# A change to a kernel

A Trainium2 kernel in Tile. Each change is traced through the code before it is run; then its result is given, and at the end why.

## The inputs

The reference program's inputs, by name, type and shape:

~~~text
x: float32 [2, 2048, 512]
ctx_768: float32 [2, 128, 384]
g_xattn: float32 [2]
g_ffn: float32 [2]
L0_xattn_Wq: float32 [512, 512]
L0_xattn_bq: float32 [512]
L0_xattn_Wkv: float32 [1024, 384]
L0_xattn_bkv: float32 [1024]
L0_xattn_Wo: float32 [512, 512]
L0_xattn_bo: float32 [512]
L0_ffn_w_router: float32 [512]
L0_ffn_W_qkv: float32 [1536, 512]
L0_ffn_W_out: float32 [512, 512]
L0_ffn_g1: float32 [512]
L0_ffn_g2: float32 [512]
L0_ffn_W1: float32 [1365, 512]
L0_ffn_W2: float32 [1365, 512]
L0_ffn_W3: float32 [512, 1365]
L1_xattn_Wq: float32 [512, 1024]
L1_xattn_Wk: float32 [384, 1024]
L1_xattn_Wv: float32 [384, 1024]
L1_xattn_Wo: float32 [1024, 512]
L1_xattn_bo: float32 [512]
L1_ffn_w1: float32 [2048, 512]
L1_ffn_conv_w: float32 [2048, 1, 3]
L1_ffn_conv_b: float32 [2048]
L1_ffn_w2: float32 [512, 2048]
~~~

## The kernel

This version passes the check below. Parts that the changes do not touch are left out, as marked.

~~~python
import math
from contextlib import ExitStack
import concourse.bass as bass
import concourse.tile as tile
from concourse import mybir
from concourse.bass import ds, ts
from concourse.masks import make_causal_mask, make_identity
from concourse._compat import with_exitstack
F32 = mybir.dt.float32
BF16 = mybir.dt.bfloat16
AF = mybir.ActivationFunctionType
ALU = mybir.AluOpType
AX = mybir.AxisListType
PSUM = bass.MemoryType.PSUM
P = 128
B, S, D = 2, 2048, 512
NT = B * S // P
TPB = S // P
BLK = 512
TB = BLK // P
NBLK = S // BLK
DC = D // P
M = 128
CC = 384 // P
H = 16
CAP = 256
# ... lines 27 to 29 left out
HC = HID // P
# ... lines 31 to 35 left out
def flamingo_kernel(ctx: ExitStack, tc: tile.TileContext, a: dict, out: bass.AP):
    nc = tc.nc
    const = ctx.enter_context(tc.tile_pool(name="const", bufs=1))
    small = ctx.enter_context(tc.tile_pool(name="small", bufs=4))
    def psum_pool(stack, name, bufs):
        return stack.enter_context(tc.tile_pool(name=name, bufs=bufs, space=PSUM))
    ident = const.tile([P, P], F32, name="ident")
    make_identity(nc, ident)
    identb = const.tile([P, P], BF16, name="identb")
    nc.vector.tensor_copy(identb, ident)
# ... lines 46 to 71 left out
    def ln_stats(tiles, name):
        n = len(tiles)
        st = small.tile([P, n, 6], F32, name=name + "_st", tag="ln_st")
        mv = small.tile([P, n, 2], F32, name=name + "_mv", tag="ln_mv")
        for i, t in enumerate(tiles):
# ... lines 77 to 83 left out
    def transpose_block(pool_ps, tag, tiles, evac):
        for d in range(DC):
            pt = pool_ps.tile([P, BLK], F32, name="ptr", tag=tag)
            for i, t in enumerate(tiles):
                nc.tensor.transpose(pt[:, ts(i, P)], t[:, ts(d, P)], ident)
            evac(d, pt)
    def softmax_rows(sc, n, width, pool, rowpool, out_tile):
        nmx = rowpool.tile([P, n], F32, name="nmx", tag=f"nmx{n}")
        nc.vector.tensor_reduce(nmx, sc, AX.X, ALU.max, negate=True)
        den = rowpool.tile([P, n], F32, name="den", tag=f"den{n}")
        for h in range(n):
            nc.scalar.activation(
                out_tile[:, h, :],
                sc[:, h, :],
                AF.Exp,
                bias=nmx[:, h : h + 1],
# ... lines 100 to 109 left out
    class CrossWeights:
        def __init__(self, L, nE, bias, g, st, side):
            self.L, self.nE, self.bias, self.g = L, nE, bias, g
            E = nE * P
            w = st.enter_context(tc.tile_pool(name=L + "w", bufs=1, side=side))
            self.wq = w.tile([P, DC, E], F32, name=L + "wq")
            self.wo = w.tile([P, nE, D], F32, name=L + "wo")
            self.bo = w.tile([P, D], F32, name=L + "bo")
            self.kT = w.tile([P, B, nE, M], F32, name=L + "kT")
            self.v = w.tile([P, B, E], F32, name=L + "v")
            if bias:
                self.bq = w.tile([P, nE], F32, name=L + "bq")
                self.bk = w.tile([P, nE], F32, name=L + "bk")
        def load_context(self, st, side):
            L, E = self.L, self.nE * P
            wkv = st.enter_context(tc.tile_pool(name=L + "wkv", bufs=1, side=side))
            self.ctxT = wkv.tile([P, CC, B * M], F32, name=L + "ctxT")
# ... lines 127 to 132 left out
            if self.bias:
                self.bv = wkv.tile([P, E], F32, name=L + "bv")
                nc.sync.dma_start(out=self.bv, in_=a[L + "bv"].partition_broadcast(P))
        def load_rest(self):
            L = self.L
# ... lines 138 to 140 left out
        def keys_values(self, mm):
            nE, bias = self.nE, self.bias
            for e in range(nE):
                pk = mm([P, B * M], "pk")
# ... lines 145 to 153 left out
                if bias:
# ... lines 155 to 160 left out
            for b in range(B):
                for n in range(nE * P // 512):
                    pv = mm([P, 512], "pv")
                    for c in range(CC):
                        nc.tensor.matmul(
                            pv,
                            self.ctxT[:, c, ts(b, M)],
# ... lines 168 to 172 left out
                    if bias:
                        nc.vector.tensor_tensor(to, pv, self.bv[:, ts(n, 512)], ALU.add)
                    else:
                        nc.scalar.copy(to, pv)
                    yield
    def cross_attention(
        W, act, hold, ps_mm, ps_sc, ps_o, row, xnT_bufs, ahead, rows_of, after_block, beside,
        after_units=lambda: None,
    ):
        L, nE, bias = W.L, W.nE, W.bias
        E = nE * P
        dh = E // H
        hpc = P // dh
        cpg = 4 // hpc
        scale = 1.0 / math.sqrt(dh)
# ... lines 188 to 202 stand in the diff
                e = grp * cpg + c
                pq = ps_mm.tile([P, BLK], F32, name="pq", tag="mm")
                for d in range(DC):
                    nc.tensor.matmul(
                        pq,
                        W.wq[:, d, ts(e, P)],
                        xnT[:, d, :],
                        start=(d == 0),
                        stop=(d == DC - 1),
                    )
                if bias:
                    nc.scalar.activation(
                        qT[c], pq, AF.Identity, scale=scale, bias=W.bq[:, e : e + 1]
                    )
                else:
                    nc.scalar.activation(qT[c], pq, AF.Copy, scale=scale)
            return qT
        def scores(b, qT, e):
            sc = [ps_sc.tile([P, TB, M], F32, name="sc", tag="sc") for _ in range(hpc)]
            for t in range(TB):
                for h in range(hpc):
                    r = slice(h * dh, (h + 1) * dh)
                    nc.tensor.matmul(
                        sc[h][:, t, :],
                        qT[e % cpg][r, ts(t, P)],
                        W.kT[r, b, e, :],
                        start=True,
                        stop=True,
# ... lines 231 to 237 stand in the diff
            tp = ps_o.tile([P, TB, P], F32, name="tp", tag="o")
            for t in range(TB):
                nc.tensor.transpose(tp[:, t, :], A[:, t, :], ident)
            nc.vector.tensor_copy(AT, tp.rearrange("p t n -> p (t n)"))
        def values(b, AT, OT, grp):
            for c in range(cpg):
                po = ps_o.tile([P, BLK], F32, name="po", tag="o")
                for h in range(hpc):
                    hd = grp * 4 + c * hpc + h
                    nc.tensor.matmul(
                        po[h * dh : (h + 1) * dh, :],
                        W.v[:, b, ts(hd, dh)],
                        AT[c * hpc + h],
                        start=True,
                        stop=True,
                    )
                OT.append(hold.tile([P, BLK], F32, name="OT", tag="OT", bufs=nE + cpg))
                nc.scalar.copy(OT[-1], po)
        def back(n, residual, OT):
# ... lines 257 to 262 stand in the diff
                    nc.tensor.matmul(
                        pp,
                        OT[e][:, ts(i, P)],
                        W.wo[:, e, :],
                        start=(e == 0),
                        stop=(e == nE - 1),
                    )
                    if e == nE // 2 - 1:
                        yield
                nc.vector.scalar_tensor_tensor(t, pp, W.g, t, ALU.mult, ALU.add)
                if i == TB - 1:
                    after_block(n, tiles)
# ... lines 275 to 314 stand in the diff
    score = selp.tile([P, NT], F32, name="score")
    xs = [selp.tile([P, D], F32, name=f"xs{i}") for i in range(4)]
    x1_d = [dramp.tile([S, D], F32, name=f"x1_d{b}") for b in range(B)]
    x_d = [dramp.tile([S, D], F32, name=f"x_d{b}") for b in range(B)]
    idx = selp.tile([P, 4], mybir.dt.uint32, name="idx")
    place = selp.tile([P, TPB, 2], BF16, name="place")
    for k, pat in ((0, [[1, TPB]]), (1, [[0, TPB]])):
# ... lines 322 to 331 left out
    s2 = ExitStack()
    keepp = s2.enter_context(tc.tile_pool(name="keepp", bufs=1))
    g1 = keepp.tile([P, DC], F32, name="g1")
    g2 = keepp.tile([P, DC], F32, name="g2")
# ... lines 336 to 343 left out
    def selected_pools(st):
        return (
            st.enter_context(tc.tile_pool(name="sel_act", bufs=1)),
            st.enter_context(tc.tile_pool(name="sel_row", bufs=4)),
        )
    def rms_rows(tiles, gcol, dst, mm, pool, r=None):
        hn = [pool.tile([P, D], F32, name="hn", tag="hn", bufs=2) for _ in tiles]
        if r is None:
            ss = keepp.tile([P, 2], F32, name="rms_ss", tag="rms_ss", bufs=2)
            for i, t in enumerate(tiles):
# ... lines 354 to 356 left out
        for i, t in enumerate(tiles):
            nc.vector.tensor_scalar(hn[i], t, r[:, i : i + 1], None, ALU.mult)
        yield
        for d in range(0, DC, 2):
            pt = mm([P, 2, CAP], "ptr")
            for k in range(2):
                for i, t in enumerate(hn):
                    nc.tensor.transpose(pt[:, k, ts(i, P)], t[:, ts(d + k, P)], ident)
            for k in range(2):
                nc.vector.tensor_scalar(
                    dst[:, d + k, :], pt[:, k, :], gcol[:, d + k : d + k + 1], None, ALU.mult
                )
            yield
    def selected_attention(b, mm, sc_tile, o_tile, together, pools, bufs):
        pool, row = pools
        rows = xs[2 * b : 2 * b + 2]
        wv = pool.tile([P, DC, D], F32, name="wv2", tag="wvo", bufs=1)
        nc.sync.dma_start(out=wv, in_=row_tiles(a["WqkvT"])[:, :, ds(2 * D, D)])
        def load_qk(c):
            w = pool.tile([P, DC, 2, P], F32, name="wqk", tag="wqk", bufs=bufs)
# ... lines 377 to 381 left out
        wqk = load_qk(0)
        mv, rstd = ln_stats(rows, f"lns{b}")
        yield
        for i, t in enumerate(rows):
# ... lines 386 to 391 left out
        def wide(name):
            return keepp.tile([P, DC, CAP], F32, name=name, tag="wide", bufs=2)
        hT = wide("hT")
        yield from rms_rows(rows, g1, hT, mm, pool, r)
        v2 = pool.tile([P, 2, D], F32, name="v2", tag="v2", bufs=1)
        for i in range(2):
            pv = mm([P, D], "pv2")
            for d in range(DC):
                nc.tensor.matmul(
                    pv, hT[:, d, ts(i, P)], wv[:, d, :], start=(d == 0), stop=(d == DC - 1)
                )
            nc.scalar.copy(v2[:, i, :], pv)
            yield
        wout = pool.tile([P, DC, D], F32, name="wout", tag="wvo", bufs=1)
        nc.sync.dma_start(out=wout, in_=row_tiles(a["WoutT"]))
        OT = wide("OT2")
        def queries_keys(c):
            nonlocal wqk
            qk = []
            for k, name in enumerate(("qc", "kc")):
                pt = mm([P, CAP], name)
                for d in range(DC):
                    nc.tensor.matmul(
                        pt, wqk[:, d, k, :], hT[:, d, :], start=(d == 0), stop=(d == DC - 1)
                    )
                qk.append(pool.tile([P, CAP], F32, name=name, tag=name, bufs=bufs))
                if name == "qc":
# ... lines 419 to 425 stand in the diff
        def probabilities(qc, kc):
            A = pool.tile([P, 4, 3, P], F32, name="A2", tag="A2", bufs=bufs)
            m3 = row.tile([P, 4, 3], F32, name="m3", tag="m3")
            den = row.tile([P, 4, 2], F32, name="den2", tag="den2")
            rden = row.tile([P, 4, 2], F32, name="rden2", tag="rden2")
            for h0 in range(0, 4, together):
                heads = range(h0, h0 + together)
                sc = {h: sc_tile([P, 3, P], "sc2") for h in heads}
                for k, nk in ((0, 1), (1, 2)):
                    for h in heads:
                        r = slice(32 * h, 32 * h + 32)
                        nc.tensor.matmul(
                            sc[h][:, k : k + nk, :],
                            qc[r, ts(k, P)],
                            kc[r, 0 : nk * P],
                            start=True,
                            stop=True,
                        )
                for h in heads:
                    nc.vector.tensor_tensor(A[:, h], sc[h], mask, ALU.add)
                    nc.vector.tensor_reduce(m3[:, h, :], A[:, h], AX.X, ALU.max, negate=True)
                    nc.vector.tensor_tensor(
                        m3[:, h, 1:2], m3[:, h, 1:2], m3[:, h, 2:3], ALU.min
                    )
                    for k, nk in ((0, 1), (1, 2)):
                        nc.scalar.activation(
                            A[:, h, k : k + nk, :],
                            A[:, h, k : k + nk, :],
                            AF.Exp,
                            bias=m3[:, h, k : k + 1],
                            accum_out=den[:, h, k : k + 1],
                        )
                yield
            nc.vector.reciprocal(rden, den)
            for k, to in ((0, A[:, :, 0, :]), (1, A[:, :, 1, :]), (1, A[:, :, 2, :])):
                nc.gpsimd.tensor_tensor(
                    to, to, rden[:, :, k : k + 1].to_broadcast([P, 4, P]), ALU.mult
                )
            return A
        def values(A, c):
            AT = pool.tile([P, 3, 4, P], F32, name="AT2", tag="AT2", bufs=bufs)
            for k in range(3):
                tp = o_tile([P, 4, P], "tp2")
# ... lines 469 to 475 stand in the diff
                    nc.tensor.matmul(
                        po[32 * h : 32 * h + 32, cols],
                        v2[:, kt, ts(c * 4 + h, 32)],
                        AT[:, k, h, :],
                        start=(k < 2),
                        stop=(k != 1),
                    )
            nc.scalar.copy(OT[:, c, :], po)
            yield
# ... lines 485 to 495 stand in the diff
        if behind:
            yield from values(*behind)
        for i in range(2):
            xa[2 * b + i] = keepp.tile([P, D], F32, name="xa", tag="xa", bufs=2)
        for i, t in enumerate(rows):
            pp = mm([P, D], "pp2")
            for c in range(DC):
                nc.tensor.matmul(
                    pp,
                    OT[:, c, ts(i, P)],
                    wout[:, c, :],
                    start=(c == 0),
                    stop=(c == DC - 1),
                )
            nc.scalar.copy(xa[2 * b + i], pp)
# ... lines 511 to 513 left out
        yield from rms_rows(rows, g2, h2T[b], mm, pool)
    AHEAD = 3
    def feed_forward(b, ps_acc, mm, work):
        w13, gT = {}, {}
        acc = [ps_acc.tile([P, D], F32, name=f"acc{i}", tag=f"acc{i}") for i in range(2)]
        def load(f):
            n = min(P, DFF - f * P)
            w1c = wst.tile([P, DC, P], F32, name="w1c", tag="w1c")
# ... lines 522 to 524 left out
            w2c = wst.tile([P, DC, P], F32, name="w2c", tag="w2c")
# ... lines 526 to 543 left out
        for f in range(NF):
            n = min(P, DFF - f * P)
            pu, pw = mm([P, CAP], "pu"), mm([P, CAP], "pw")
            for pt, wt in ((pu, w13[f][0]), (pw, w13[f][1])):
                for d in range(DC):
                    nc.tensor.matmul(
                        pt[:n, :],
# ... lines 551 to 553 left out
                        stop=(d == DC - 1),
                    )
            su = fact.tile([P, CAP], F32, name="su", tag="su")
            nc.scalar.activation(su[:n, :], pu[:n, :], AF.Silu)
            gT[f] = fact.tile([P, CAP], F32, name="gT", tag="gT")
# ... lines 559 to 563 left out
            for w, n in work:
                for _ in range(n):
                    next(w, None)
        down(NF - 1)
        for w, _ in work:
            for _ in w:
                pass
# ... lines 571 to 583 left out
    def raw_pools(st):
        return (
            st.enter_context(tc.tile_pool(name="raw4", bufs=8)),
            st.enter_context(tc.tile_pool(name="tmp4", bufs=2)),
        )
    def ternary(k, mm, raw, tmp):
# ... lines 590 to 592 left out
        for n in range(8):
# ... lines 594 to 603 left out
            wr.append(t)
# ... lines 605 to 608 left out
        tot = mm([P, 8], "wtot")
# ... lines 610 to 616 left out
        for n in range(8):
            q = tmp.tile([P, half], F32, name="wq", tag="wq")
            nc.scalar.activation(q, wr[n], AF.Copy, scale=sw, bias=RND)
# ... lines 620 to 628 left out
                    in_=to.rearrange("p (i m) -> p i m", i=2),
                )
            if n % 2 == 1:
                yield
    router_stack = ExitStack()
# ... lines 634 to 640 stand in the diff
        nc.gpsimd.iota(
            iota_r,
            pattern=[[1, CAP]],
            base=0,
            channel_multiplier=0,
            allow_small_or_imprecise_dtypes=True,
        )
        w_sum = rp.tile([P, 1], F32, name="w_sum")
        onesb = rp.tile([P, 32], BF16, name="onesb")
        nc.gpsimd.memset(onesb, 1.0)
        pick = rp.tile([P, 4], F32, name="pick")
# ... lines 652 to 661 left out
        after = rp.tile([P, P], F32, name="after")
# ... lines 663 to 670 left out
            channel_multiplier=-1,
        )
        def load_x(n, queue=nc.sync):
            if n < B * NBLK:
                for t in range(n * TB, (n + 1) * TB):
# ... lines 676 to 684 stand in the diff
            b, blk = divmod(n, NBLK)
            t0 = n * TB
            st = small.tile([P, TB, 6], F32, name="ln2_st", tag="ln_st")
            mv = small.tile([P, TB, 2], F32, name="ln2_mv", tag="ln_mv")
            dot = rp.tile([P, TB], F32, name="dot", tag="dot", bufs=2)
            for i in range(TB):
                t = x[t0 + i]
                nc.vector.bn_stats(st[:, i, :], t)
                nc.vector.bn_aggr(mv[:, i, :], st[:, i, :])
                yield
                ws = rp.tile([P, D], F32, name="ws2", tag="ws2", bufs=1)
                nc.vector.scalar_tensor_tensor(
                    ws, t, 1.0, w_router, ALU.mult, ALU.mult, accum_out=dot[:, i : i + 1]
                )
                nc.sync.dma_start(
                    out=x1_d[b][ts(t0 + i - b * TPB, P), :], in_=t
                )
                yield
            rstd = rsqrt(TB, mv[:, :, 1], 1.0, 1e-5, small, "ln2_rstd")
            shift, keep_mul, keep_add = [
                rp.tile([P, TB], F32, name=k, tag=k, bufs=2)
                for k in ("shift", "keep_mul", "keep_add")
            ]
            nc.vector.scalar_tensor_tensor(shift, mv[:, :, 0], -1.0, rstd, ALU.mult, ALU.mult)
            nc.vector.tensor_tensor(dot, dot, rstd, ALU.mult)
            nc.vector.scalar_tensor_tensor(
                score[:, ds(t0, TB)], shift, w_sum, dot, ALU.mult, ALU.add
            )
            nc.vector.tensor_scalar(keep_mul, rstd, gf[0], 1.0, ALU.mult, ALU.add)
            nc.vector.tensor_scalar(keep_add, shift, gf[0], None, ALU.mult)
            for i in range(TB):
                yield
                xo = rp.tile([P, D], F32, name="xo", tag="xo", bufs=2)
                nc.scalar.activation(
                    xo,
                    x[t0 + i],
                    AF.Identity,
                    scale=keep_mul[:, i : i + 1],
                    bias=keep_add[:, i : i + 1],
                )
# ... lines 725 to 731 stand in the diff
            def own(t):
                return score[:, b * TPB + t : b * TPB + t + 1]
            def goes_before(to, t, c0, c1, op):
                nc.vector.tensor_scalar(to, sb[b][:, c0:c1], own(t), None, op)
            def marks():
                return rp.tile([P, S], BF16, name="marks", tag="marks", bufs=4)
            def counted(psum, c, to, m, **kw):
                nc.tensor.matmul(psum[32 * c : 32 * c + 32, to], onesb, m, **kw)
            if blk == 0:
                sb[b] = rp.tile([P, S], F32, name="sb", tag="sb")
                cnt[b] = rp.tile([P, BLK], F32, name="cnt", tag="cnt")
            pb = ps_o.tile([P, BLK], F32, name="pb", tag="o")
            bcast_rows(pb, score[:, ds(b * TPB + blk * TB, TB)], ident)
            nc.scalar.copy(sb[b][:, lo:end], pb)
            yield
            old = []
            for j in range(blk):
                m = marks()
                for i in range(TB):
                    goes_before(m[:, ts(i, BLK)], j * TB + i, lo, end, ALU.is_le)
                    old.append(m[:, ts(i, BLK)])
                    if i % 2:
# ... lines 754 to 760 stand in the diff
                        po, blk, slice(0, BLK), m, start=(i == 0), stop=(i == len(old) - 1)
                    )
                nc.vector.tensor_copy(cnt[b][rows, :], po[rows, :])
                yield
            new, ties = [], []
            for i in range(TB):
                t, m = blk * TB + i, marks()
# ... lines 768 to 770 left out
                    goes_before(m[:, mid:end], t, mid, end, ALU.is_le)
                tie = rp.tile([P, P], BF16, name="tie", tag="tie", bufs=TB)
                nc.vector.scalar_tensor_tensor(
                    tie, sb[b][:, ts(t, P)], own(t), after, ALU.is_equal, ALU.mult
                )
# ... lines 776 to 782 stand in the diff
                    counted(
                        pn, c, slice(0, BLK), m[:, ts(c, BLK)],
                        start=(i == 0), stop=(c < blk and i == TB - 1),
                    )
            for i, m in enumerate(ties):
                counted(pn, blk, ts(i, P), m, start=False, stop=(i == TB - 1))
            if blk == 0:
                nc.vector.tensor_copy(cnt[b][0:32, :], pn[0:32, :])
            else:
                rows = slice(0, 32 * blk + 32)
# ... lines 793 to 798 stand in the diff
                        pr[:, q, :], cnt[b][:, ts(q, P)], pick, start=True, stop=True
                    )
                nc.vector.tensor_scalar(
                    rank[:, ts(b, TPB)].rearrange("p (c q) -> p q c", q=TB),
                    pr, RND, RND, ALU.add, ALU.subtract,
                )
                yield
# ... lines 806 to 816 stand in the diff
                        oh[:, ts(r, P)],
                        place[:, t, :],
# ... lines 819 to 826 stand in the diff
            row = rp.tile([P, 2], F32, name="row_of", tag="row_of")
            nc.vector.scalar_tensor_tensor(
                row, pl[:, :, 0], float(P), pl[:, :, 1], ALU.mult, ALU.add
            )
            nc.vector.tensor_copy(idx[:, ts(b, 2)], row)
# ... lines 832 to 840 left out
            if b == 0:
                for _ in range(4):
                    yield
                mm = in_pool(ps_mm, "mm")
                selecting.append(
                    selected_attention(0, mm, mm, in_pool(ps_o, "o"), 2, sel_pools, 1)
# ... lines 847 to 852 left out
        with ExitStack() as st0:
# ... lines 854 to 860 left out
            with ExitStack() as st1:
                for _ in W0.keys_values(in_pool(psum_pool(st1, "L0_ps0", 2), "kv")):
                    pass
        act = st.enter_context(tc.tile_pool(name="L0_act", bufs=2))
        row = st.enter_context(tc.tile_pool(name="L0_row", bufs=8))
        ps_sc = psum_pool(st, "L0_sc", 4)
        ps_mm = psum_pool(st, "L0_mm", 2)
        def stage1_rows(n):
            tiles = [x[t] for t in range(n * TB, (n + 1) * TB)]
            xn = [act.tile([P, D], F32, name="xn", tag="xn", bufs=TB) for _ in tiles]
# ... lines 871 to 877 stand in the diff
                beside(None)
    sf = ExitStack()
# ... lines 880 to 886 stand in the diff
        mm = in_pool(psum_pool(sp, "s2a_mm", 4), "mm")
        raw = raw_pools(sp)
        feed_forward(
            0,
            psum_pool(sp, "s2a_acc", 1),
            mm,
            [(router_rest(), 4), (ternary(1, mm, *raw), 1)],
        )
    router_stack.close()
    right, right1, right2 = ExitStack(), ExitStack(), ExitStack()
    w4 = right.enter_context(tc.tile_pool(name="w4", bufs=1, side="right"))
    w1q = w4.tile([P, DC, HID], BF16, name="w1q")
    W1 = CrossWeights("L1_", 1024 // P, False, gx[1], right1, "right")
    W1.load_context(right2, "right")
    with ExitStack() as sp:
        ps_o = psum_pool(sp, "s2b_o", 2)
        ps_sc = psum_pool(sp, "s2b_sc", 4)
        mm = in_pool(psum_pool(sp, "s2b_mm", 2), "mm")
        second = selected_attention(
            1, mm, in_pool(ps_sc, "sc"), in_pool(ps_o, "o"), 4, selected_pools(sp), 2
        )
        keys_values = W1.keys_values(mm)
        for k, _ in enumerate(second):
            if k == 2:
                W1.load_rest()
            if k % 3 == 1:
                next(keys_values, None)
        for _ in keys_values:
            pass
    with ExitStack() as sp:
        mm = in_pool(psum_pool(sp, "s2c_mm", 6), "mm")
        raw = raw_pools(sp)
        feed_forward(1, psum_pool(sp, "s2c_acc", 1), mm, [(ternary(0, mm, *raw), 1)])
# ... lines 920 to 931 left out
    h_d = [dramp.tile([P, HC, BLK], F32, name=f"h_d{g}") for g in range(B * NBLK)]
    LAST = B * NBLK - 1
    EARLY = 4
    hq_d = [dramp.tile([P, HC, BLK], BF16, name=f"hq_d{g}") for g in range(EARLY)]
    x3_d = [dramp.tile([S, D], F32, name=f"x3_d{b}") for b in range(B)]
    z_last = const.tile([P, B, HC], F32, name="z_last")
    s4 = ExitStack()
    xr = s4.enter_context(tc.tile_pool(name="xr", bufs=8))
    act4 = s4.enter_context(tc.tile_pool(name="act4", bufs=2))
    row4 = s4.enter_context(tc.tile_pool(name="row4", bufs=4))
    ps_mm = psum_pool(s4, "s34_mm", 3)
    def quant_scale(mx, name, s=None):
        m = row4.tile([P, TB], F32, name=name + "m", tag="qm")
        nc.vector.tensor_scalar(m, mx, 1e-5, None, ALU.max)
        if s is None:
# ... lines 947 to 953 left out
    def quantize_rows(g, tiles):
        xiT[g] = act4.tile([P, DC, BLK], BF16, name="xiT", tag="xiT", bufs=2)
        inv_b[g] = act4.tile([P, BLK], F32, name="inv_b", tag="inv_b", bufs=2)
        mv, rstd = ln_stats(tiles, "ln4")
# ... lines 958 to 962 left out
        for i, o in enumerate(tiles):
            nc.scalar.activation(
                o, o, AF.Identity, scale=rstd[:, i : i + 1], bias=nmr[:, i : i + 1]
# ... lines 966 to 970 left out
        s, inv = quant_scale(mx, "xq")
        nc.vector.tensor_scalar(inv, inv, step[:, 0:1], None, ALU.mult)
        for i, o in enumerate(tiles):
            nc.scalar.activation(o, o, AF.Copy, scale=s[:, i : i + 1], bias=RND)
            q = act4.tile([P, D], BF16, name="xi4", tag="xi4", bufs=TB)
# ... lines 976 to 981 stand in the diff
                nc.tensor.transpose(pt[:, ts(i, P)], q[:, ts(d, P)], identb)
            nc.scalar.copy(xiT[g][:, d, :], pt)
            yield
        pb = ps_mm.tile([P, BLK], F32, name="pb4", tag="mm")
        bcast_rows(pb, inv, ident)
        nc.scalar.copy(inv_b[g], pb)
    carry, ending, kept, act5 = {}, [], [], []
    def convolved(g, c, z):
        cr = carry[g // NBLK]
        ph = ps_mm.tile([P, BLK], F32, name="ph", tag="mm")
        for d in range(DC):
            nc.tensor.matmul(
# ... lines 994 to 997 left out
                stop=(d == DC - 1),
            )
        u = act4.tile([P, BLK + 2], F32, name="u", tag="u", bufs=3)
        nc.gpsimd.tensor_copy(u[:, 0:2], cr[:, c, :])
        nc.vector.tensor_tensor(u[:, 2:], ph, inv_b[g], ALU.mult)
        nc.gpsimd.tensor_copy(cr[:, c, :], u[:, BLK:])
        nc.scalar.activation(
            z, u[:, 1 : BLK + 1], AF.Identity, scale=cw[:, c, 1:2], bias=cb[:, c : c + 1]
        )
        for k in (0, 2):
            nc.vector.scalar_tensor_tensor(
                z, u[:, ds(k, BLK)], cw[:, c, k : k + 1], z, ALU.mult, ALU.add
            )
    def first_half(g):
        if g % NBLK == 0:
            carry[g // NBLK] = act4.tile([P, HC, 2], F32, name="carry", tag="carry")
            nc.gpsimd.memset(carry[g // NBLK], 0.0)
        amax = act4.tile([P, BLK], F32, name="amax", tag="amax", bufs=1)
        for k in range(HC // GC):
            def hidden(pool, **kw):
                return pool.tile([P, GC, BLK], F32, **kw)
# ... lines 1019 to 1022 left out
            if g == LAST:
                kept.append(h)
# ... lines 1025 to 1042 left out
        ending.append(scales_of(g, amax))
        if g % NBLK == NBLK - 1:
            b = g // NBLK
# ... lines 1046 to 1050 left out
    def scales_of(g, amax):
        for _ in range(3 if g != LAST - 1 else HC):
            yield
        pm = ps_mm.tile([P, TB, P], F32, name="pm", tag="mm")
        for i in range(TB):
            nc.tensor.transpose(pm[:, i, :], amax[:, ts(i, P)], ident)
        mx = row4.tile([P, TB], F32, name="mxh", tag="mx4")
        nc.vector.tensor_reduce(mx, pm, AX.X, ALU.max)
        _, inv = quant_scale(mx, "hq", hid_s[:, ts(g, TB)])
        nc.vector.tensor_scalar(hid_f[:, ts(g, TB)], inv, finstep, None, ALU.mult)
        if g < EARLY:
            later.append(integers(g))
    def scales_spread(g):
        pb = ps_mm.tile([P, BLK], F32, name="pb5", tag="mm")
        bcast_rows(pb, hid_s[:, ts(g, TB)], ident)
        s_b = act4.tile([P, BLK], F32, name="s_b", tag="s_b", bufs=1)
        nc.scalar.copy(s_b, pb)
        return s_b
    def integers(g):
        def load(c):
# ... lines 1071 to 1076 stand in the diff
            yield
            nc.vector.tensor_tensor(h, h, s_b, ALU.mult)
            q = act4.tile([P, BLK], BF16, name="hi", tag="hi", bufs=2)
            if c % 2:
                nc.scalar.activation(h, h, AF.Copy, bias=RND)
                nc.scalar.activation(q, h, AF.Copy, bias=-RND)
# ... lines 1083 to 1087 left out
    def advance(q):
        while q and next(q[0], q) is q:
            q.pop(0)
    def beside4(u, share=2):
        for _ in range(share):
            advance(ending)
            advance(stream)
        if u is None or u % 4 != 1:
            advance(later)
    def stage3_done(n, tiles):
        for i, t in enumerate(tiles):
            r = ts(n % NBLK * TB + i, P)
            nc.sync.dma_start(out=x3_d[n // NBLK][r, :], in_=t)
        stream.append(quantize_rows(n, tiles))
        stream.append(first_half(n))
    hold = right1.enter_context(tc.tile_pool(name="L1_hold", bufs=2, side="right"))
    row = s4.enter_context(tc.tile_pool(name="L1_row", bufs=8))
    units = ExitStack()
    act = units.enter_context(tc.tile_pool(name="L1_act", bufs=2))
    def stage3_rows(n):
        def load(pool, **kw):
            tiles = [pool.tile([P, D], F32, **kw) for _ in range(TB)]
            for i, t in enumerate(tiles):
                r = ts(n % NBLK * TB + i, P)
                nc.sync.dma_start(out=t, in_=x_d[n // NBLK][r, :])
            return tiles
        tiles = load(act, name="xf", tag="xf", bufs=TB)
        return tiles, tiles, lambda: load(xr, name="x3", tag="x3")
    w5, ps_5, quantizing, ahead = [], [], [], []
    GQ, hq = 2, {}
    next_integers = iter(range(B * NBLK * HC // GQ))
    def row_tile(g, i):
# ... lines 1120 to 1122 left out
        r, p = g % NBLK * BLK + i * P - 1, 0
        if r < 0:
            nc.sync.dma_start(out=t[0:1, :], in_=x3_d[g // NBLK][0:1, :])
            r, p = 0, 1
        nc.sync.dma_start(out=t[p:, :], in_=x3_d[g // NBLK][ds(r, P - p), :])
        return t, r, p
    def second_half_starts():
        units.close()
        w5.append(s4.enter_context(tc.tile_pool(name="w5", bufs=1)))
        w5.append(w5[0].tile([P, HC, D], BF16, name="w2q"))
        nc.sync.dma_start(out=w5[1], in_=w2_d)
        ps_5.append(psum_pool(s4, "s5_o", 4))
        quantizing.extend(quantize_hidden(g) for g in range(2))
        for q in quantizing:
            next(q, None)
        ahead.extend(row_tile(0, i) for i in range(2))
    def quantize_hidden(g):
        hq[g] = []
        def integer_tile():
            pool, bufs = (w5[0], 12) if next(next_integers) % 24 < 12 else (act5[0], 12)
            hq[g].append(pool.tile([P, GQ, BLK], BF16, name="hq", tag="hq", bufs=bufs))
# ... lines 1144 to 1160 left out
        for c in range(HC):
            h = hs.pop(0)
            nc.vector.tensor_tensor(h, h, s_b, ALU.mult)
            q = (integer_tile() if c % GQ == 0 else hq[g][-1])[:, c % GQ, :]
            if c % 4:
                nc.scalar.activation(h, h, AF.Copy, bias=RND)
                nc.scalar.activation(q, h, AF.Copy, bias=-RND)
            else:
                nc.vector.tensor_scalar(q, h, RND, RND, ALU.add, ALU.subtract)
            if c + AHEAD < HC:
                hs.append(load(c + AHEAD))
            if c % 2:
                yield
    cross_attention(
        W1, act, hold, ps_mm, psum_pool(units, "L1_sc", 3), psum_pool(units, "L1_o", 2), row,
# ... lines 1176 to 1178 left out
    act5.append(s4.enter_context(tc.tile_pool(name="act5", bufs=1)))
# ... lines 1180 to 1188 left out
    def last_tokens():
# ... lines 1190 to 1193 left out
        pm = ps_mm.tile([P, B, P], F32, name="pml", tag="mm")
        for b in range(B):
            nc.tensor.transpose(pm[:, b, :], own[:, b : b + 1].to_broadcast([P, P]), ident)
# ... lines 1197 to 1219 left out
    while later:
        advance(later)
    ahead.extend(row_tile(0, i) for i in range(2, TB))
    for g in range(LAST + 1):
        if g == LAST - 1:
            while stream or ending:
                beside4(None)
            last_tokens()
        behind = quantizing[1] if g == 0 else quantize_hidden(g + 1) if g < LAST else iter(())
        for i in range(TB):
            t, r, p = ahead.pop(0)
            down_and_out(
# ... lines 1232 to 1235 left out
                out[ds(g // NBLK * S + r, P - p), :],
                p,
            )
            if g < LAST:
                ahead.append(row_tile(g + 1, i))
            for _ in range(3):
                next(behind, None)
# ... lines 1243 to 1245 left out
def laid_out(i):
    import numpy as np
# ... lines 1248 to 1251 left out
    wkv = np.asarray(i["L0_xattn_Wkv"]).reshape(H, 2, D // H, 384)
    bkv = np.asarray(i["L0_xattn_bkv"]).reshape(H, 2, D // H)
    return {
        "x": con(np.asarray(i["x"]).reshape(B * S, D)),
        "ctxT": con(np.asarray(i["ctx_768"]).reshape(B * M, 384).T),
# ... lines 1257 to 1269 left out
        "g1": col(i["L0_ffn_g1"], DC),
        "g2": col(i["L0_ffn_g2"], DC),
# ... lines 1272 to 1284 left out
def kernel(**inputs):
    import concourse.bacc as _bacc
    from concourse.bass_utils import run_bass_kernel_spmd as _run
# ... lines 1288 to 1299 left out
~~~

## The check

Each version is built for the chip and then run in the instruction-level simulator with its race detector on. The run must end, and the outputs must be finite and agree with the reference within bounds. A version can fail by a data race, a semaphore race, a deadlock, NaN or inf, wrong values, a read of memory that it has not written, or a refusal by the build. The simulator fills memory that was never written with NaN and refuses most reads of bytes that still belong to an earlier tile. Tile gives a tile its slot at its first write; tiles of one tag take their slots in the order in which the code first writes them, while other ready work may be reordered; a deadlock over slots is found when the kernel is built.

## Change 1, to the kernel above

~~~diff
--- before.py
+++ after.py
@@ -188,15 +188,20 @@
         if bias:
             nc.vector.tensor_scalar(W.bq, W.bq, scale, None, ALU.mult)
         def front(n):
-            tiles, xn, residual = rows_of(n)
+            tiles, xn, residual[n] = rows_of(n)
             mv, rstd = ln_stats(tiles, L + "ln")
             for i, t in enumerate(tiles):
                 normalize(xn[i], t, mv, rstd, i)
-            xnT = act.tile([P, DC, BLK], F32, name="xnT", tag="xnT", bufs=xnT_bufs)
-            transpose_block(
-                ps_mm, "mm", xn, lambda d, pt: nc.scalar.copy(xnT[:, d, :], pt)
-            )
-            return residual, xnT
+            yield
+            yield
+            xnT[n] = act.tile([P, DC, BLK], F32, name="xnT", tag="xnT", bufs=xnT_bufs)
+            for d in range(DC):
+                pt = ps_mm.tile([P, BLK], F32, name="ptr", tag="mm")
+                for i, t in enumerate(xn):
+                    nc.tensor.transpose(pt[:, ts(i, P)], t[:, ts(d, P)], ident)
+                nc.scalar.copy(xnT[n][:, d, :], pt)
+                if d % 2:
+                    yield
         def queries(xnT, grp):
             qT = [act.tile([P, BLK], F32, name="qT", tag="qT", bufs=3) for _ in range(cpg)]
             for c in range(cpg):
@@ -231,7 +236,7 @@
                     )
             return sc
         def probabilities(sc):
-            A = act.tile([P, TB, M], F32, name="A", tag="A", bufs=4)
+            A = act.tile([P, TB, M], F32, name="A", tag="A", bufs=5)
             softmax_rows(sc, TB, M, act, row, A)
             return A
         def transposed(A, AT):
@@ -257,6 +262,7 @@
             tiles = residual()
             for t in tiles:
                 tc.keep_in_program_order(nc.gpsimd.tensor_tensor(t, t, W.bo, ALU.add))
+            yield
             for i, t in enumerate(tiles):
                 pp = ps_mm.tile([P, D], F32, name="pp", tag="mm")
                 for e in range(nE):
@@ -275,40 +281,45 @@
                 yield
         N = B * NBLK
         residual, xnT = {}, {}
-        residual[0], xnT[0] = front(0)
+        for _ in front(0):
+            pass
         next_qT = queries(xnT[0], 0)
-        As, AT, OT, out_of = {}, {}, {}, iter(())
-        for U in range(N * H + 12):
-            n, u = divmod(U, H)
-            if n < N:
-                grp, t = divmod(u, 4)
-                if t == 0:
-                    qT = next_qT
-                if u % hpc == 0:
-                    sc = scores(n // NBLK, qT, u // hpc)
-                As[U] = probabilities(sc[u % hpc])
-                if u == ahead and n + 1 < N:
-                    residual[n + 1], xnT[n + 1] = front(n + 1)
-                if t == 1 and grp < 3:
-                    next_qT = queries(xnT[n], grp + 1)
-                elif t == 1 and n + 1 < N:
-                    next_qT = queries(xnT[n + 1], 0)
-            V = U - 2
-            if 0 <= V < N * H:
-                AT[V] = act.tile([P, BLK], F32, name="AT", tag="AT", bufs=6)
-                transposed(As.pop(V), AT[V])
-            V = U - 4
-            if 0 <= V < N * H and V % 4 == 3:
-                n, grp = divmod(V // 4, 4)
-                if grp == 0:
-                    OT[n] = []
-                values(n // NBLK, [AT.pop(i) for i in range(V - 3, V + 1)], OT[n], grp)
-                if grp == 3:
-                    out_of = back(n, residual.pop(n), OT.pop(n))
-                    if n == N - 1:
-                        after_units()
-            next(out_of, None)
-            beside(u)
+        As, AT, OT, out_of, rows_for = {}, {}, {}, iter(()), iter(())
+        with tc.manual_schedule(engines={mybir.EngineType.PE}):
+            for U in range(N * H + 15):
+                n, u = divmod(U, H)
+                V = U - 3
+                if 0 <= V < N * H:
+                    AT[V] = act.tile([P, BLK], F32, name="AT", tag="AT", bufs=6)
+                    transposed(As.pop(V), AT[V])
+                next(out_of, None)
+                V = U - 5
+                if 0 <= V < N * H and V % 4 == 3:
+                    m, grp = divmod(V // 4, 4)
+                    if grp == 0:
+                        OT[m] = []
+                    values(m // NBLK, [AT.pop(i) for i in range(V - 3, V + 1)], OT[m], grp)
+                    if grp == 3:
+                        out_of = back(m, residual.pop(m), OT.pop(m))
+                        if m == N - 1:
+                            after_units()
+                if n < N:
+                    grp, t = divmod(u, 4)
+                    if u == ahead - 2 and n + 1 < N:
+                        rows_for = front(n + 1)
+                    if u >= ahead - 2:
+                        next(rows_for, None)
+                    if t == 0:
+                        qT = next_qT
+                    if t == 1 and grp < 3:
+                        next_qT = queries(xnT[n], grp + 1)
+                    elif t == 1 and n + 1 < N:
+                        next_qT = queries(xnT[n + 1], 0)
+                beside(u)
+                if n < N:
+                    if u % hpc == 0:
+                        sc = scores(n // NBLK, qT, u // hpc)
+                    As[U] = probabilities(sc[u % hpc])
     sel_stack = ExitStack()
     selp = sel_stack.enter_context(tc.tile_pool(name="selp", bufs=1))
     rank = selp.tile([P, NT], F32, name="rank")
@@ -419,7 +430,7 @@
                     nc.vector.tensor_scalar(qk[-1], pt, 1.0 / math.sqrt(D // H), None, ALU.mult)
                 else:
                     nc.scalar.copy(qk[-1], pt)
-                yield
+            yield
             if c + 1 < DC:
                 wqk = load_qk(c + 1)
             return qk
@@ -469,7 +480,8 @@
                 for h in range(4):
                     nc.tensor.transpose(tp[:, h, :], A[:, h, k, :], ident)
                 (nc.scalar.copy if k == 2 else nc.vector.tensor_copy)(AT[:, k], tp)
-                yield
+                if k:
+                    yield
             po = o_tile([P, CAP], "po2")
             for k, cols, kt in ((0, ds(0, P), 0), (1, ds(P, P), 0), (2, ds(P, P), 1)):
                 for h in range(4):
@@ -485,11 +497,12 @@
         qk, behind = (yield from queries_keys(0)), None
         for c in range(DC):
             A = yield from probabilities(*qk)
+            if c + 1 < DC:
+                qk = yield from queries_keys(c + 1)
+            yield
             if bufs == 1:
                 yield from values(A, c)
-            if c + 1 < DC:
-                qk = yield from queries_keys(c + 1)
-            if bufs > 1:
+            else:
                 if behind:
                     yield from values(*behind)
                 behind = A, c
@@ -634,7 +647,7 @@
     xres = router_stack.enter_context(tc.tile_pool(name="xres", bufs=3 * TB, side="right"))
     rp = router_stack.enter_context(tc.tile_pool(name="router", bufs=1, side="right"))
     ps_o = psum_pool(router_stack, "L0_o", 2)
-    x, pending, selecting = {}, [], []
+    x, arriving, pending, selecting = {}, [], [], []
     with ExitStack() as st:
         w_router = rp.tile([P, D], F32, name="w_router")
         iota_r = rp.tile([P, CAP], F32, name="iota_r")
@@ -676,9 +689,9 @@
                     x[t] = xres.tile([P, D], F32, name="x", tag="x")
                     queue.dma_start(out=x[t], in_=x_in[t])
         def beside(u):
-            for _ in range(2):
-                while pending and next(pending[0], pending) is pending:
-                    pending.pop(0)
+            for queue in (arriving, arriving, pending, pending):
+                while queue and next(queue[0], queue) is queue:
+                    queue.pop(0)
             for q in selecting:
                 next(q, None)
         def router(n, tiles):
@@ -725,7 +738,7 @@
                 nc.sync.dma_start(out=x_d[b][ts(t0 + i - b * TPB, P), :], in_=xo)
             load_x(n + 3)
             yield
-            yield from ranks(b, blk)
+            pending.append(ranks(b, blk))
         sb, cnt = {}, {}
         def ranks(b, blk):
             lo, end = blk * BLK, (blk + 1) * BLK
@@ -754,7 +767,8 @@
                         yield
             rows = slice(32 * blk, 32 * blk + 32)
             if old:
-                yield
+                for _ in range(3):
+                    yield
                 po = ps_o.tile([P, BLK], F32, name="old", tag="o")
                 for i, m in enumerate(old):
                     counted(
@@ -776,7 +790,8 @@
                 new.append(m)
                 ties.append(tie)
                 yield
-            yield
+            for _ in range(3):
+                yield
             pn = ps_o.tile([P, BLK], F32, name="new", tag="o")
             for i, m in enumerate(new):
                 for c in range(blk + 1):
@@ -793,6 +808,7 @@
                 nc.vector.tensor_tensor(cnt[b][rows, :], pn[rows, :], cnt[b][rows, :], ALU.add)
             yield
             if blk == NBLK - 1:
+                yield
                 pr = ps_o.tile([P, TB, NBLK], F32, name="pr", tag="o")
                 for q in range(TB):
                     nc.tensor.matmul(
@@ -806,11 +822,7 @@
                 yield from gather(b)
         def gather(b):
             pi = [ps_o.tile([P, 2], F32, name=f"pi{r}", tag="o") for r in range(2)]
-            for t in range(TPB):
-                oh = rp.tile([P, CAP], BF16, name="oh", tag="oh", bufs=3)
-                nc.vector.tensor_scalar(
-                    oh, iota_r, rank[:, b * TPB + t : b * TPB + t + 1], None, ALU.is_equal
-                )
+            def found(t, oh):
                 for r in range(2):
                     nc.tensor.matmul(
                         pi[r],
@@ -819,8 +831,18 @@
                         start=(t == 0),
                         stop=(t == TPB - 1),
                     )
+            ohs = []
+            for t in range(TPB):
+                oh = rp.tile([P, CAP], BF16, name="oh", tag="oh", bufs=8)
+                nc.vector.tensor_scalar(
+                    oh, iota_r, rank[:, b * TPB + t : b * TPB + t + 1], None, ALU.is_equal
+                )
+                ohs.append(oh)
                 if t % 4 == 3:
                     yield
+                    yield
+                    for k in range(t - 3, t + 1):
+                        found(k, ohs[k])
             pl = rp.tile([P, 2, 2], F32, name="pl", tag="pl")
             for r in range(2):
                 nc.vector.tensor_copy(pl[:, r, :], pi[r])
@@ -871,7 +893,7 @@
             return tiles, xn, lambda: tiles
         cross_attention(
             W0, act, act, ps_mm, ps_sc, ps_o, row, 1, 10, stage1_rows,
-            lambda n, tiles: pending.append(router(n, tiles)), beside,
+            lambda n, tiles: arriving.append(router(n, tiles)), beside,
         )
         for q in selecting:
             for _ in q:
@@ -880,7 +902,7 @@
     wst = sf.enter_context(tc.tile_pool(name="wst", bufs=AHEAD))
     fact = sf.enter_context(tc.tile_pool(name="act_ffn", bufs=3))
     def router_rest():
-        while pending:
+        while arriving or pending:
             beside(None)
             yield
     with ExitStack() as sp:
@@ -976,6 +998,8 @@
             nc.vector.tensor_scalar(q, o, RND, 127.0, ALU.subtract, ALU.min)
             xi.append(q)
             yield
+        for _ in range(2):
+            yield
         for d in range(DC):
             pt = ps_mm.tile([P, BLK], BF16, name="pt4", tag="mm")
             for i, q in enumerate(xi):
@@ -1071,6 +1095,8 @@
             h = act4.tile([P, BLK], F32, name="hf", tag="hf", bufs=2)
             nc.sync.dma_start(out=h, in_=h_d[g][:, c, :])
             return h
+        yield
+        yield
         s_b, h = scales_spread(g), load(0)
         for c in range(HC):
             behind = load(c + 1) if c + 1 < HC else None
~~~

### Trace

1. The diff, hunk by hunk.
 - `front` becomes a generator: two empty yields, then `xnT[n]` and the `ptr` transposes (tag `mm`), yielding after d=1 and d=3. `residual` and `xnT` are filled by index.
 - `A` goes from bufs 4 to 5.
 - `back` gets one yield before its first `pp`.
 - The unit loop goes into `tc.manual_schedule(engines={mybir.EngineType.PE})`. Its order is now transposed (U-3), `out_of`, values (U-5), front/queries, `beside`, scores and probabilities. The trip count is `N * H + 15`.
 - `selected_attention`: yields are thinned or moved in `queries_keys` and `values`, and the call order changes.
 - `arriving` is added. `beside` advances `arriving` twice and `pending` twice. `router` appends `ranks` to `pending`.
 - `ranks`: more yields before the `old`, `new` and `pr` matmuls (tag `o`).
 - `gather`: `oh` bufs 3 to 8; the matmuls move into `found`, two yields after the masks are made.
 - `cross_attention` is given `arriving.append`; `router_rest` waits on both lists.
 - `quantize_rows` and `integers` each get two yields.

2. `front` closures. `residual, xnT = {}, {}` stands in the enclosing function after `front` is defined but before its first call, and `front` only assigns by index, so no local shadows either name. For n=0 the `for _ in front(0): pass` drains it before `queries(xnT[0], 0)`. For n+1, `ahead` is 10 in the first stage, so `rows_for` starts at u=8 and is advanced at u=8 to 15. It has four yields, so its body ends by the fifth advance, at u=12. `queries(xnT[n + 1], 0)` runs at t=1, grp=3, which is u=13. `xnT[n+1]` is written one unit earlier. Closed for the first stage; the second stage's `ahead` value is on a left-out line.

3. `As` and `AT` counts. `As[U]` is made at the end of unit U and transposed at U+3. While A of U is written, A of U-1 and U-2 are untransposed and A of U-3 has its readers already issued, so at most four are pending and bufs=5 covers that. `AT[V]` for V=U-3 is written before `values` of U-5. At U=8, AT 0 to 5 exist, six tiles, and values pops 0 to 3 at that unit. AT 6 is first written at U=9, after those matmuls in program order. Six is exactly enough. The last: V=127 transposed at U=130, values at U=132, `back` advanced through U=142. For TB=4 `back` needs one yield plus two per row at most, nine, and starts being advanced at U=133; ten advances remain. Closed.

4. `mm` with a half-open `pp`. L0's `ps_mm` has 2 slots. `back` leaves `pp` open across the yield at `e == nE // 2 - 1`, holding one slot while `pq` and `ptr` use the other. Those are each evacuated by ScalarE, which has no dependence on a later matmul, so the second slot recycles. The next unit's `next(out_of, None)` finishes `pp`. Does the new in-order TensorE stream block here? No: one slot is always free of a pending TensorE writer.

5. `sc`. With `ps_sc` at 4 slots and four heads per chunk, the four `sc` tiles of the next group wait for the four earlier softmaxes. Those run on VectorE and ScalarE from scores already issued, so no later TensorE instruction is needed.

6. Now tag `o`. `ps_o = psum_pool(router_stack, "L0_o", 2)` has two slots, and the same `ps_o` goes to `cross_attention(W0, act, act, ps_mm, ps_sc, ps_o, ...)`. Its users are `tp` in `transposed`, `po` in `values`, `pb`, `old`, `new`, `pr` and the two `pi` tiles of `gather`. `pb`, `old`, `new` and `pr` are each written completely in one resumption and read without an intervening TensorE dependence. Their slots come back whatever follows.

7. `gather` differs: `pi = [ps_o.tile([P, 2], ..., tag="o") for r in range(2)]` takes both slots at `found(0, ...)`, and both accumulate from `start=(t == 0)` to `stop=(t == TPB - 1)`, t=15. They are released only after `nc.vector.tensor_copy(pl[:, r, :], pi[r])`, which follows t=15. Does any other `o` tile fall between in TensorE program order?

8. Run by hand. Masks 0–3, yield, yield, then `found` 0–3; masks 4–7, yield, yield, then `found` 4–7; and so on. Between `found` 3 and `found` 4 lie two advances. `beside` gives `pending` exactly two per unit while `gather` is at its head. So if `found` 0–3 is traced in unit U, `found` 4–7 is traced in unit U+1's `beside`. Unit U+1 begins, ahead of that `beside`, with `transposed(As.pop(V), AT[V])`, whose `tp` is an `o` tile written by four TensorE transposes.

9. Does this occur inside the unit loop? `router(3)` is queued by `after_block(3, ...)`: `values` for block 3's last group is at U=68, and `back` ends near U=77. Router's body takes about 14 advances at two a unit, and `ranks(0, 3)` about 20 to 25 more, so `gather(0)` begins near U=95 to 100, far from U=142, and V=U-3 is below 128. So `tp` of an attention unit is certainly traced between. Only `gather(1)` may fall into `router_rest`, outside the loop.

10. TensorE's order then is: `found` 0–3 (both `o` slots held), `tp` transposes of U+1, ..., `found` 4–7, ..., `found` 15. `tp` needs a slot; both are held until the `pl` copies; those need `found` 15, which lies behind `tp` on the same engine. Before the change the tag order was the same, but TensorE matmuls into the already placed `pi` tiles were ready work that the scheduler could issue ahead of the waiting `tp`. The new `manual_schedule` names `PE`, and its plain meaning is that this engine keeps the written order, so that escape is gone. VectorE and ScalarE stay free to reorder, but no work of theirs frees `pi` ahead of `found` 15. The Trainium skill's PSUM page says matmul writes land in issue order, and its TensorE page says only LDWEIGHTS is pulled ahead, so the hardware would not step around it either. The cycle is closed.

11. Remaining places. `oh` at 8 buffers: at most two groups of four are live, enough. `load_x(n + 3)` is still inside `router`, after the reads of `x[t]`. In `selected_attention`, bufs=1: `probabilities` precedes `queries_keys(c+1)`, whose `qc` and `kc` reuse the single slot after the score matmuls were issued; closed. Growth of `A` is 2 KiB and of `oh` 2.5 KiB per partition; the total cannot be formed.

12. Forecast. The slot cycle between `pi` and `tp` on in-order TensorE is met on every schedule and would show at build time. No other followed place gives a fault; a space refusal is only possible. The expected failure is a deadlock, the reservation being the exact semantics of the manual schedule.

Verdict before the run: it deadlocks (chance of passing: 8 in 100).

### Result

The version deadlocked.

~~~text
DeadlockException: Deadlock detected!
Tile wout_4254 (needed by I-4255, InstDMACopy from kernel.py::417) is waiting for a slot of tag 'wvo' of pool 'sel_act' (bufs=1); all of that tag's slots are held by wv2_3921.
Tile wqk_4304 (needed by I-4305, InstDMACopy from kernel.py::389) is waiting for a slot of tag 'wqk' (without tag= or offset=, a tile's tag is its name) of pool 'sel_act' (bufs=1); all of that tag's slots are held by wqk_3923.
Tile tp_3707 (needed by I-3708, InstMatmult from kernel.py::245) is waiting for a slot of tag 'o' of pool 'L0_o' (bufs=2); all of that tag's slots are held by pi0_3646, pi1_3647.
Tile oh_3772 (needed by I-3773, InstTensorScalarPtr from kernel.py::837) is waiting for a slot of tag 'oh' (without tag= or offset=, a tile's tag is its name) of pool 'router' (bufs=8); all of that tag's slots are held by oh_3687, oh_3689, oh_3691, oh_3693, oh_3726, oh_3728, oh_3730, oh_3732.
If the tiles on a line above must be live at the same time, raise bufs= for their tag or give some of them another tag.
  line 1322, in kernel: with tile.TileContext(nc) as tc:
~~~

## Trying a fix

Steps 7 to 10 found it: `pi0_3646` and `pi1_3647` hold both `o` slots, `tp_3707` waits. The eight `oh` holders follow from it. Each group of four must free its `pi`. The same slip: paired `sc2` tiles in two-slot `mm` beside a half-open `pp`.

~~~diff
--- before.py
+++ after.py
@@ -443,7 +443,7 @@
                 heads = range(h0, h0 + together)
                 sc = {h: sc_tile([P, 3, P], "sc2") for h in heads}
-                for k, nk in ((0, 1), (1, 2)):
-                    for h in heads:
-                        r = slice(32 * h, 32 * h + 32)
+                for h in heads:
+                    r = slice(32 * h, 32 * h + 32)
+                    for k, nk in ((0, 1), (1, 2)):
                         nc.tensor.matmul(
                             sc[h][:, k : k + nk, :],
@@ -822,6 +822,6 @@
                 yield from gather(b)
         def gather(b):
-            pi = [ps_o.tile([P, 2], F32, name=f"pi{r}", tag="o") for r in range(2)]
-            def found(t, oh):
+            pl = rp.tile([P, 2, 2], F32, name="pl", tag="pl")
+            def found(pi, t, oh):
                 for r in range(2):
                     nc.tensor.matmul(
@@ -829,6 +829,6 @@
                         oh[:, ts(r, P)],
                         place[:, t, :],
-                        start=(t == 0),
-                        stop=(t == TPB - 1),
+                        start=(t % 4 == 0),
+                        stop=(t % 4 == 3),
                     )
             ohs = []
@@ -842,9 +842,12 @@
                     yield
                     yield
+                    pi = [ps_o.tile([P, 2], F32, name=f"pi{r}", tag="o") for r in range(2)]
                     for k in range(t - 3, t + 1):
-                        found(k, ohs[k])
-            pl = rp.tile([P, 2, 2], F32, name="pl", tag="pl")
-            for r in range(2):
-                nc.vector.tensor_copy(pl[:, r, :], pi[r])
+                        found(pi, k, ohs[k])
+                    for r in range(2):
+                        if t == 3:
+                            nc.vector.tensor_copy(pl[:, r, :], pi[r])
+                        else:
+                            nc.vector.tensor_tensor(pl[:, r, :], pi[r], pl[:, r, :], ALU.add)
             row = rp.tile([P, 2], F32, name="row_of", tag="row_of")
             nc.vector.scalar_tensor_tensor(
~~~

Each `pi` pair is now written and evacuated with no other TensorE work between, and the partial sums meet in `pl` at no extra buffer. With the heads outermost, a finished `sc2` can be evacuated before the next takes its slot, so one free `mm` slot beside an open `pp` suffices. Selected rows are small integers, so the adds should be exact. The risks left are a slot cycle on left-out lines of the second stage and the space total. Chance of passing: 77 in 100.

The patched version passed the check.

The run confirms that closing `pi` after each group of four removes the cycle with the TensorE order kept. The patch cures the fault, in the simulator and not on a chip. It gives up the single accumulation over sixteen masks for VectorE adds, and the alternation of heads in `probabilities`. No run tested that `sc2` hunk alone, so it is not proven. "small integers" is a guess: the lines that fill `place` are left out.

## Why change 1 failed

The deciding rule comes from the message together with `manual_schedule`: a tile that waits for a slot blocks everything written after it on an engine kept in written order. An accumulation left open across yields must therefore close before that engine first writes a tile that needs its slot. Before the change `pi` also stayed open from one unit to the next with a `tp` written between, though over fewer units, but TensorE was free to issue the later matmuls of `gather` ahead of the waiting `tp`.

On a chip. The build stops while the instructions are being ordered, so no program exists and nothing reaches a chip.

The trace in hindsight. The forecast was right. Steps 7 to 10 decided it. Step 10 rested on a guess about `manual_schedule`, which the result supports; the patched version passes with that line kept.

Step 2 is false in "one unit earlier": counting from u=8, the d=2 and d=3 transposes run at u=11, two units before the u=13 queries; the u=12 advance only ends the generator.

Step 9 is false in "near U=95 to 100": fourteen router advances run over U=77 to 83, and 21 yields of `ranks(0, 3)` put `gather(0)`'s start at U=93, on the printed lines.

Step 4 is false in its "No". It leaves out `selected_attention(0, mm, mm, ...)`, whose `probabilities` in the failing version writes two `sc2` tiles of tag `mm` in turn, since `together` is 2. On the printed lines the first pair falls at U=107 and the second at U=108, where `back` of block 5 holds a half-done `pp` in one of the two slots, so a TensorE kept in written order would block there too. That point lies behind `tp_3707`, so the message does not show it. The patched version finishes one head's tile before it begins the next, so its pass does not show whether the old order would have blocked.

Step 6 is false in its list of users: `selected_attention(0, ...)` also takes `tp2` and `po2` from tag `o`. Each is written and copied out within one resumption, so the step's conclusion stands.

The buffer counts of steps 3 and 5 suffice, and the space refusal that step 12 left open did not come: the patched version keeps those lines, the buffer counts and `manual_schedule`, and it passes.

To carry over. When a change fixes an engine's instruction order, check for each tile whose slot comes back only after a later instruction of that engine, as with an accumulation kept open across yields, whether another tile of its tag is first written on that engine before that instruction, and whether the tag has a slot to spare for it.
